# A change to a kernel

A Trainium2 kernel in raw Bass. Each change is traced through the code before it is run; then its result is given, and at the end why.

## The inputs

From the reference program:

~~~python
kernel_name = 'mk_sandwich_d1_jaxref_r8_0ef9d7'
~~~

The reference program's inputs, by name, type and shape:

~~~text
L0_attn_x: float32 [4, 1024, 128]
L0_attn_Wq: float32 [128, 128]
L0_attn_bq: float32 [128]
L0_attn_Wk: float32 [128, 32]
L0_attn_bk: float32 [32]
L0_attn_Wv: float32 [128, 32]
L0_attn_bv: float32 [32]
L0_attn_ln_g: float32 [128]
L0_attn_ln_b: float32 [128]
L0_attn_Wo: float32 [128, 128]
L0_attn_bo: float32 [128]
L0_ffn_Wq: float32 [128, 128]
L0_ffn_bq: float32 [128]
L0_ffn_Wk: float32 [128, 128]
L0_ffn_bk: float32 [128]
L0_ffn_Wv: float32 [128, 128]
L0_ffn_bv: float32 [128]
L0_ffn_Wo: float32 [128, 128]
L0_ffn_bo: float32 [128]
L0_ffn_gW: float32 [128, 8]
L0_ffn_gb: float32 [8]
L0_ffn_W1: float32 [8, 128, 256]
L0_ffn_b1: float32 [8, 256]
L0_ffn_W2: float32 [8, 256, 128]
L0_ffn_b2: float32 [8, 128]
L0_ffn_ln1_g: float32 [128]
L0_ffn_ln1_b: float32 [128]
L0_ffn_ln2_g: float32 [128]
L0_ffn_ln2_b: float32 [128]
~~~

## The kernel

This version passes the check below. Parts that the changes do not touch are left out, as marked.

~~~python
import concourse.bass as bass
from concourse import mybir
from contextlib import ExitStack
FP32 = mybir.dt.float32
BF16 = mybir.dt.bfloat16
ALU = mybir.AluOpType
ACT = mybir.ActivationFunctionType
AX = mybir.AxisListType
B, N, D = 4, 1024, 128
P = 128
H, HD = 16, 8
KVH = 4
E, FF = 8, 256
NT = N // P
HG = 4
UNITS = B * H // HG
UPB = H // HG
CH = 512
NC = N // CH
QPARTS = [0, 0, 0, 1, 1, 2]
KPARTS = [0, 1, 2, 0, 1, 0]
NB = len(QPARTS)
ROWS = NB * HD
MROWS = 3
VW = HG * (HD + 1)
VPAD = 60
SCALE = float(HD) ** -0.5
EPS = 1e-5
NEG = -1e30
LEAD = 4
RING = 3
PRING = 4
TSLOT = 4
def wait(eng, sem, value):
    if isinstance(value, int) and value <= 0:
        return
    eng.wait_ge(sem, value)
class Plan:
    def __init__(self, causal):
        self.causal = causal
        self.steps = [(c, kt) for c in range(NC) for kt in range(NT)
                      if not causal or kt * P < (c + 1) * CH]
        self.n = len(self.steps)
        self.rows = []
        for qt in range(NT):
            for half in range(NC):
                width = min(CH, (qt + 1) * P - half * CH) if causal else CH
                if width > 0:
                    self.rows += [(qt, half, width, g, r) for g in range(2) for r in range(2)]
        self.nr = len(self.rows)
        self.per = self.nr // self.n
        assert self.per == 4 and self.nr == 4 * self.n
        self.used_slots = self.nr + 1
        self.slots = -(-self.used_slots // RING) * RING
    def off(self, c, kt):
        return max(0, kt * P - c * CH) if self.causal else 0
    def first(self, c, kt):
# ... lines 58 to 89 left out
def sandwich(nc, x_d, wq1, bq1, wk1, bk1, wv1, bv1, lng1, lnb1, wo1, bo1,
# ... lines 91 to 93 left out
    def sb(name, shape, dt=FP32):
        return ctx.enter_context(nc.sbuf_tensor(name, shape, dt))
    def dram(name, shape, dt):
        return nc.dram_tensor(name, shape, dt, kind="Internal").ap()
    def sem(name):
        return ctx.enter_context(nc.semaphore(name))
    with ctx:
        q_st = [dram(f"q_st{a}", (UNITS, HG, NB, HD, N), BF16) for a in range(2)]
        k_st = [dram(f"k_st{a}", (UNITS, HG, NB, HD, N), BF16) for a in range(2)]
        v_st = [dram(f"v_st{a}", (UNITS, N, VW), FP32) for a in range(2)]
        o_st = [dram(f"o_st{a}", (UNITS, HG, HD + 1, N), FP32) for a in range(2)]
        wq_s = [sb(f"wq{a}", [P, D]) for a in range(2)]
        wk_s = [sb(f"wk{a}", [P, D]) for a in range(2)]
        wv_s = [sb(f"wv{a}", [P, D]) for a in range(2)]
        wo_s = [sb(f"wo{a}", [P, D]) for a in range(2)]
        bq_s = [sb(f"bq{a}", [P, 1]) for a in range(2)]
        bk_s = [sb(f"bk{a}", [P, 1]) for a in range(2)]
        bv_s = [sb(f"bv{a}", [P, D]) for a in range(2)]
        bo_s = [sb(f"bo{a}", [P, D]) for a in range(2)]
        lng_s, lnb_s = sb("lng", [P, 1]), sb("lnb", [P, 1])
# ... lines 114 to 121 left out
        mask_k = sb("mask_k", [P, P], BF16)
        before_e = sb("before_e", [P, E, E])
        X = sb("X", [P, B, NT * D])
        XH = sb("XH", [P, B, NT * D])
# ... lines 126 to 137 stand in the diff
        res, div = sb("res", [P, NT * D]), sb("div", [P, NT * D])
        QS = [sb(f"QS{p}", [P, 2, N], BF16) for p in range(2)]
        KS = [[sb(f"KS{p}{h}", [P, 2, N], BF16) for h in range(2)] for p in range(2)]
        QR = [[sb(f"QR{p}{h}", [P, 2, N], BF16) for h in range(2)] for p in range(2)]
        KR = [sb(f"KR{p}", [P, 2, N], BF16) for p in range(2)]
        VS = [sb(f"VS{p}", [P, NT, VPAD]) for p in range(2)]
        PR = [sb(f"PR{p}", [P, HG, CH]) for p in range(PRING)]
        OS = [sb(f"OS{c}", [P, CH]) for c in range(NC)]
        mx = [sb(f"mx{p}", [P, NT, 4, 2]) for p in range(2)]
        nm, nm2 = sb("nm", [P, NT * 4]), sb("nm2", [P, NT * 4])
# ... lines 148 to 153 stand in the diff
        acc = [flat(PR[0], k) for k in range(2)]
        hT = [PR[1][:, 2 * k:2 * k + 2, :] for k in range(2)]
        cmp1, cmp2 = (PR[2][:, k, :].rearrange("p (t e f) -> p t e f", t=NT, e=E) for k in range(2))
# ... lines 157 to 160 left out
        PS = ctx.enter_context(nc.psum_tensor("PS", [P, 8, CH], FP32))
        TB = 0
        AC = 4
        RB = 5
        x_loaded = [sem("x_first_loaded"), sem("x_rest_loaded")]
        weights_loaded = [sem(f"weights{a}_loaded") for a in range(2)]
        const_ready = sem("const_ready")
        const_dve = sem("const_dve")
        cleared, CLEARED = sem("cleared"), 4
# ... lines 170 to 189 left out
                     ((l1g_s, l1g), (l1b_s, l1b), (l2g_s, l2g), (l2b_s, l2b))]
        LOADED = [16 * len(part) for part in loads]
        def signals(phase, names):
# ... lines 193 to 200 stand in the diff
        tail = signals("tail", TAIL)
        ATT = ("row_ready row_read chain max_ready scores_a scores_b exp_a exp_b pv_done "
               "acc_copied")
        att = [signals(f"att{a}", ATT) for a in range(2)]
        for a in range(2):
            for name, n in (("row_loaded", 2), ("main_loaded", 2), ("maxrow_loaded", 2), ("o_stored", NC)):
                att[a][name] = [sem(f"att{a}_{name}{p}") for p in range(n)]
        plans = [Plan(True), Plan(False)]
        class Chain:
            def __init__(self, eng, counts, base):
                self.eng, self.counts, self.base, self.n = eng, counts, base, 0
            def link(self, ins):
# ... lines 213 to 244 stand in the diff
            return lambda t: PS[:, bank + t // 4, (t % 4) * D:(t % 4 + 1) * D]
        def wide(v):
            return v[:, :].rearrange("p (a d) -> p a d", a=1).to_broadcast([P, NT, D])
        def banks(bank):
            return PS[:, bank:bank + 2, :].rearrange("p c (t d) -> p (c t) d", d=D)
        def tiles(buf):
# ... lines 251 to 260 stand in the diff
        def transpose_tiles(bank, src):
            for t in range(NT):
                ins = nc.tensor.transpose(PS[:, bank + t // 4, (t % 4) * P:(t % 4 + 1) * P],
                                          src[:, t * P:(t + 1) * P], ident[:, :])
            return ins
        def transpose_outputs(o_banks, l_bank):
            transpose_tiles(o_banks, oT)
            for t in range(NT):
                ins = nc.tensor.transpose(PS[:, l_bank, t * H:(t + 1) * H], lT[:, t * P:(t + 1) * P],
                                          ident[0:H, 0:H])
            return ins
        def load_outputs(sp, signal, a, b):
# ... lines 273 to 464 stand in the diff
                for p in range(2):
                    body(2 * i + p, p, i)
            with eng.Fori(1, UNITS // 2 - 1) as i:
# ... lines 468 to 474 left out
        def att_pe(pe, a):
            S, pl = att[a], plans[a]
            def row_scores(v, vp, vi, r):
# ... lines 478 to 481 left out
                wait(pe, S["row_read"], pl.before(v, x))
                bank = RB + x % RING
# ... lines 484 to 491 left out
            def transpose_maxima(v, vp, stream):
                pe.wait_ge(S["max_ready"], v + 1)
                wait(pe, S["row_read"], pl.before(stream, TSLOT))
                bank = PS[:, RB + TSLOT % RING, :].bitcast(BF16)
# ... lines 496 to 500 left out
            def scores(u, p, i, s, g):
                c, kt = pl.steps[s]
                off = pl.off(c, kt)
                done, signal = (S["exp_a"], S["scores_a"]) if g == 0 else (S["exp_b"], S["scores_b"])
# ... lines 505 to 533 left out
            def body(u, p, i):
                for s in range(pl.n):
                    more = pl.stream(u, s)
                    nxt = (u, p, i, s + 1) if s + 1 < pl.n else (*ahead(u, p, i, 1), 0)
                    run_next = not (isinstance(nxt[0], int) and nxt[0] == UNITS)
                    old = (u, p, s - 1) if s else (u - 1, 1 - p, pl.n - 1)
                    run_old = not (isinstance(old[0], int) and old[0] < 0)
                    def maxima(count):
                        for _ in range(count):
                            while more:
                                v, r = more.pop(0)
                                if r is None:
                                    transpose_maxima(v, (p + 1) % 2, v + 1)
                                else:
                                    d = 1 if s + LEAD < pl.n else 2
                                    _, vp, vi = ahead(u, p, i, d)
                                    row_scores(v, vp, vi, r)
                                    break
                    anew = pl.steps[old[2]][1] == 0
                    if run_next:
                        scores(*nxt, 0)
                    maxima(1)
                    if run_old and not anew:
                        values(*old, 0)
                    maxima(1)
                    if run_next:
                        scores(*nxt, 1)
                    maxima(1)
                    if run_old and not anew:
                        values(*old, 1)
                    maxima(1)
                    if run_old and anew:
                        values(*old, 0)
                        values(*old, 1)
# ... lines 568 to 579 left out
        def att_dve(dve, a):
# ... lines 581 to 590 left out
            def parts_of_max(v, vp):
# ... lines 592 to 601 left out
                ins = nc.vector.tensor_tensor(m4[:, :, :, 2, :], f2, m4[:, :, :, 1, :], ALU.subtract)
# ... lines 603 to 612 left out
            def body(u, p, i):
                for s in range(pl.n):
                    for v, r in pl.stream(u, s):
                        if r is None:
                            _, vp, vi = ahead(u, p, i, 1)
                            rows_of_max(v, vp, vi, v + 1)
                        else:
                            d = 1 if s + LEAD < pl.n else 2
                            row_max(v, (p + d) % 2, r)
# ... lines 622 to 629 left out
        def att_act(act, a):
            S, pl = att[a], plans[a]
            def exps(u, s, g):
                c, kt = pl.steps[s]
                off = pl.off(c, kt)
                ready, signal = (S["scores_a"], S["exp_a"]) if g == 0 else (S["scores_b"], S["exp_b"])
# ... lines 636 to 645 left out
            def body(u, p, i):
                for s in range(pl.n):
                    exps(u, s, 0)
                    exps(u, s, 1)
                    if s == 1 and not (isinstance(u, int) and u == 0):
                        copy_outputs(u - 1, NC - 1)
                    if s > 1 and pl.last(s - 2):
                        copy_outputs(u, pl.steps[s - 2][0])
            pairwise(act, body)
            copy_outputs(UNITS - 1, NC - 1)
        def att_sp(sp, a):
            S, pl = att[a], plans[a]
            def load_stacks(u, q_dst, k_dst, signal):
                for st, dst in ((q_st[a], q_dst), (k_st[a], k_dst)):
                    for hp in range(2):
                        buf = dst[hp] if isinstance(dst, list) else dst
                        sp.dma_start(buf[64 * hp:64 * hp + ROWS, :, :],
                                     st.rearrange("u (g r) c d n -> u r (c d) g n", r=2)[u][hp]
                                     ).then_inc(signal, 16)
            def load_main(u, p):
                load_stacks(u, QS[p], KS[p], S["main_loaded"][p])
                sp.dma_start(VS[p][:, :, 0:VW], v_st[a].rearrange("u (t p) w -> u p t w", p=P)[u]
                             ).then_inc(S["main_loaded"][p], 16)
            def load_row(u, p):
                load_stacks(u, QR[p], KR[p], S["row_loaded"][p])
            def load_maxima(u, p):
                sp.wait_ge(S["row_read"], pl.used(u + 1, TSLOT))
                for hp in range(2):
                    for m in range(MROWS):
                        row = 2 * MROWS * hp + 2 * m
                        sp.dma_start(QS[p][64 * hp + ROWS + m:64 * hp + ROWS + m + 1, :, :],
                                     mrow[p][row:row + 2, :]).then_inc(S["maxrow_loaded"][p], 16)
            def store(u, c):
                sp.wait_ge(S["acc_copied"], NC * u + c + 1)
                for h in range(HG):
                    sp.dma_start(o_st[a][u][h, :, c * CH:(c + 1) * CH], OS[c][32 * h:32 * h + HD + 1, :]
                                 ).then_inc(S["o_stored"][c], 16)
            def body(u, p, i):
                last = isinstance(u, int) and u + 1 >= UNITS
                if not last:
                    sp.wait_ge(S["scores_a"], pl.n * u + 3)
                    load_main(u + 1, 1 - p)
                if not (isinstance(u, int) and u + 2 >= UNITS):
                    sp.wait_ge(S["row_ready"], pl.used(u, pl.nr))
                    load_row(u + 2, p)
                store(u, 0)
# ... lines 692 to 700 stand in the diff
                sp.wait_ge(S["o_stored"][c], 64 * UNITS)
        SLOTS = NC * E
        WORK, SMALL = 5, 7
# ... lines 704 to 710 left out
        def tail_sp(sp):
            S = tail
            def store(b):
                sp.wait_ge(S["out_ready"], b + 1)
                sp.dma_start(out_d.rearrange("b (t p) d -> b p t d", p=P)[b], tiles(res)
                             ).then_inc(S["out_stored"], 16)
            for b in range(B):
                wait(sp, S["ol_psum"], b)
                load_outputs(sp, S["ol_loaded"], 1, b)
            for b in range(B):
                store(b)
            sp.wait_ge(S["out_stored"], 16 * B)
        def tail_dve(dve):
# ... lines 724 to 747 stand in the diff
                    dve.wait_ge(S["xf_ready"], b + 1)
                elif n == 7:
                    dve.wait_ge(S["logit_psum"], b + 1)
# ... lines 751 to 754 left out
                    V.tensor_tensor(lg[:, :, :], lg[:, :, :], rows(gs), ALU.subtract).then_inc(S["shifted"], 1)
# ... lines 756 to 761 left out
                other = ge[:, :, :].rearrange("p t (a e) -> p t a e", a=1).to_broadcast([P, NT, E, E])
# ... lines 763 to 769 left out
                elif n == 10:
                    ch.link(V.reduce_sum(lg[:, :, :], cmp1[:, :, :, :], AX.X))
                    V.scalar_tensor_tensor(wt[b % 2][:, :, :], lg[:, :, :], 2.0, ge[:, :, :], ALU.is_lt,
                                           ALU.mult).then_inc(S["wt_ready"], 1)
                    dve.wait_ge(S["wt_ready"], b + 1)
            def experts(b):
                def add(n):
                    c, e = n // E, n % E
                    y = acc[b % 2]
                    if e == 0:
                        part = slice(c * CH, (c + 1) * CH)
# ... lines 781 to 787 left out
                    for t in range(4):
                        tt = 4 * c + t
                        yt = y[:, tt * D:(tt + 1) * D]
                        ins = V.scalar_tensor_tensor(yt, PS[:, 2 + n % 2, t * D:(t + 1) * D],
                                                     wt[b % 2][:, tt, e:e + 1], yt, ALU.mult, ALU.add)
                    ins.then_inc(S["e_added"], 1)
                return add
            def after(b, n):
# ... lines 796 to 813 stand in the diff
            for n in range(SLOTS):
                before(0, n)
            for b in range(B):
                pieces(dve, b, before, experts(b), after)
            for n in range(SLOTS):
# ... lines 819 to 828 stand in the diff
                if n == 1:
# ... lines 830 to 836 stand in the diff
                elif n == 8:
                    act.wait_ge(S["shifted"], b + 1)
                    nc.scalar.activation(ge[:, :, :], lg[:, :, :], ACT.Exp).then_inc(S["exp_ready"], 1)
# ... lines 840 to 842 left out
            def relus(m):
                e = m % E
                for f in range(2):
                    act.wait_ge(S["h_psum"], 2 * m + f + 1)
                    nc.scalar.activation(hT[m % 2][:, f, :], PS[:, f, :], ACT.Relu,
                                         bias=b1_s[:, e, f:f + 1]).then_inc(S["h_ready"], 1)
            def experts(b):
                def next_relus(n):
                    if SLOTS * b + n + 1 < SLOTS * B:
                        relus(SLOTS * b + n + 1)
# ... lines 853 to 859 stand in the diff
            for b in range(B):
                pieces(act, b, before, experts(b), after)
            for n in range(SLOTS):
                after(B - 1, n)
        def tail_pe(pe):
            S = tail
            def before(b, n):
                if n == 0:
                    pe.wait_ge(S["ol_loaded"], 32 * (b + 1))
                    wait(pe, S["wT_ready"], b)
                    transpose_outputs(WORK, SMALL).then_inc(S["ol_psum"], 1)
                elif n == 1:
                    pe.wait_ge(S["o_ready"], b + 1)
                    transpose_tiles(WORK, div).then_inc(S["on_psum"], 1)
# ... lines 874 to 879 left out
                elif n == 6:
                    pe.wait_ge(S["xf_ready"], b + 1)
                    transpose_tiles(WORK, xf[b % 2]).then_inc(S["xf_psum"], 1)
                elif n == 7:
                    pe.wait_ge(S["xt_ready"], b + 1)
# ... lines 885 to 894 left out
            def hidden(m):
                b, c, e = m // SLOTS, m % SLOTS // E, m % E
                if m == 0 or m % SLOTS == 0:
                    pe.wait_ge(S["xt_ready"], b + 1)
                for f in range(2):
                    wait(pe, S["h_ready"], 2 * (m - 1) + f + 1)
# ... lines 901 to 903 left out
            def second(m):
                e = m % E
                pe.wait_ge(S["h_ready"], 2 * m + 2)
                wait(pe, S["e_added"], m - 1)
# ... lines 908 to 913 left out
            def bias(b, c):
                pe.wait_ge(S["wT_ready"], b + 1)
                wait(pe, S["acc_begun"], NC * b + c)
# ... lines 917 to 936 left out
        def _(sp):
            sp.dma_start(spread(X[:, 0, :]), x_view[0]).then_inc(x_loaded[0], 16)
            for dst, src in loads[0]:
                sp.dma_start(dst, src, allow_slow_non_contiguous=True).then_inc(weights_loaded[0], 16)
            for b in range(1, B):
# ... lines 942 to 951 stand in the diff
        def _(dve):
            for p in range(2):
                nc.vector.memset(mx[p][:, :, :, :], 3e38)
# ... lines 955 to 966 left out
        def _(act):
# ... lines 968 to 973 left out
        def _(pool):
# ... lines 975 to 986 left out
            nc.gpsimd.memset(vsb[:, :, :, :], 1.0).then_inc(cleared, 1)
            for buf in (*KS[0], *KS[1], *QR[0], *QR[1], *QS, *KR, *VS):
                ins = nc.gpsimd.memset(buf[:, :, :], 0.0)
            for h in range(2):
                ins.then_inc(cleared, 1)
                pool.wait_ge(cleared, h + 2)
# ... lines 993 to 999 left out
        def _(pe):
# ... lines 1001 to 1023 left out
~~~

## The check

Each version is built for the chip and then run in the instruction-level simulator with its race detector on. The run must end, and the outputs must be finite and agree with the reference within bounds. A version can fail by a data race, a semaphore race, a deadlock, NaN or inf, wrong values, a read of memory that it has not written, or a refusal by the build. The simulator fills memory that was never written with NaN and refuses most reads of bytes that still belong to an earlier tile. The race detector takes semaphore waits and drains, with what follows from them, as order. Queue order serves between TensorE's matmuls and transposes, except in the row-tile case below; on another engine it does not order a compute instruction's write after an earlier compute instruction's read, whatever the distance. It also counts as data races, when nothing orders them, two engines on one PSUM bank and 32-partition quadrant, reads included; two matmuls from different row tiles of one tiling mode into one bank and quadrant; and two Pool instructions in which different Q7 cores both read or both write the same 16 partitions, the cores being counted from each operand's start partition. A wait on an engine's compute instruction covers its earlier compute instructions. Most reads of SBUF or PSUM bytes last written under another tensor's name are refused, padding included.

## Change 1, to the kernel above

~~~diff
--- before.py
+++ after.py
@@ -126,12 +126,8 @@
         xT = sb("xT", [P, N])
         nat = sb("nat", [P, NT * D])
         nat2 = sb("nat2", [P, NT * D])
-        bnst = sb("bnst", [P, NT, 6])
-        mean, dif = sb("mean", [P, NT]), sb("dif", [P, NT])
-        std = sb("std", [P, NT])
-        rstd = sb("rstd", [P, NT])
-        qf = [sb("qf", [P, N]), sb("kf", [P, N])]
-        parts = [[sb(f"part{t}{j}", [P, N], BF16) for j in range(3)] for t in range(2)]
+        bnst, dif = sb("bnst", [P, NT, 6]), sb("dif", [P, NT])
+        mean, std, rstd = ([sb(f"{name}{k}", [P, NT]) for k in range(2)] for name in ("mean", "std", "rstd"))
         vsb = sb("vsb", [P, NT, H, HD + 1])
         oT, lT, rl = sb("oT", [P, N]), sb("lT", [H, N]), sb("rl", [P, NT * H])
         bqs_s = [sb(f"bqs{a}", [P, 1]) for a in range(2)]
@@ -148,6 +144,15 @@
         mparts = [sb(f"mparts{p}", [P, NT, 2, MROWS, 2], BF16) for p in range(2)]
         mrow = [sb(f"mrow{p}", [4 * MROWS, N], BF16) for p in range(2)]
         flat = lambda buf, k: buf[:, 2 * k:2 * k + 2, :].rearrange("p a n -> p (a n)")
+        norm = [nat[:, :], flat(PR[0], 0)]
+        work = [nat2[:, :], flat(PR[0], 1)]
+        featT = [xT[:, :], flat(PR[1], 0)]
+        qf = [[sb(f"{name}f", [P, N])[:, :], other] for name, other in
+              (("q", flat(PR[1], 1)), ("k", flat(PR[2], 0)))]
+        parts = [[[sb(f"part{t}{j}", [P, N], BF16)[:, :] for j in range(3)] for t in range(2)],
+                 [[part[:, 2 * k:2 * k + 2, :].rearrange("p a n -> p (a n)").bitcast(BF16)[:, i * N:(i + 1) * N]
+                   for part, k, i in row] for row in
+                  (((PR[2], 1, 0), (PR[2], 1, 1), (PR[3], 0, 0)), ((PR[3], 0, 1), (PR[3], 1, 0), (PR[3], 1, 1)))]]
         lg, ge = sb("lg", [P, NT, E]), sb("ge", [P, NT, E])
         wt = [sb(f"wt{p}", [P, NT, E]) for p in range(2)]
         gs = sb("gs", [P, NT])
@@ -193,8 +198,11 @@
             return {name: sem(f"{phase}_{name}") for name in names.split()}
         PREP = ("chain ol_loaded ol_psum o_ready var_ready std_ready ln_ready ln_psum lnt_ready y_psum "
                 "bqs_ready x_ready x_kept xh_ready xh_kept xt_psum xt_ready q_psum k_psum v_psum q_taken k_taken "
-                "q_rounded k_rounded q_rest k_rest q_parts k_parts v_ready qst_stored kst_stored vst_stored")
+                "q_first k_first q_second k_second q_rest k_rest q_parts k_parts v_ready vst_stored")
         prep = [signals(f"prep{a}", PREP) for a in range(2)]
+        for a in range(2):
+            for name in ("qst_stored", "kst_stored"):
+                prep[a][name] = [sem(f"prep{a}_{name}{k}") for k in range(2)]
         TAIL = ("chain ol_loaded ol_psum o_ready on_psum on_ready y_psum var_ready std_ready xf_ready "
                 "xf_psum xt_ready logit_psum shifted exp_ready wt_ready wt_psum wT_ready bias_psum "
                 "acc_begun h_psum h_ready e_psum e_added out_ready out_stored")
@@ -213,32 +221,39 @@
                 self.n += 1
                 ins.then_inc(self.counts, 1)
                 self.eng.wait_ge(self.counts, self.base + self.n)
-        def variance(chain, src, S):
-            for t in range(NT):
-                ins = nc.vector.bn_stats(bnst[:, t, :], src(t))
-            chain.link(ins)
-            mean_e, sq_e, mean_o, sq_o = (bnst[:, :, k] for k in (1, 2, 4, 5))
-            nc.vector.tensor_tensor(mean[:, :], mean_e, mean_o, ALU.add)
-            nc.vector.tensor_tensor(dif[:, :], mean_e, mean_o, ALU.subtract)
-            chain.link(nc.vector.scalar_tensor_tensor(std[:, :], sq_e, D * EPS, sq_o, ALU.add, ALU.add))
-            nc.vector.tensor_scalar(mean[:, :], mean[:, :], 0.5, None, ALU.mult)
-            chain.link(nc.vector.scalar_tensor_tensor(dif[:, :], dif[:, :], D / 4.0, dif[:, :],
-                                                      ALU.mult, ALU.mult))
-            nc.vector.tensor_tensor(std[:, :], std[:, :], dif[:, :], ALU.add).then_inc(S["var_ready"], 1)
-        def deviation(dve, chain, S, at):
-            dve.wait_ge(S["std_ready"], at)
-            chain.link(nc.vector.reciprocal(rstd[:, :], std[:, :]))
-        def norm_stats(dve, chain, src, S, at):
-            variance(chain, src, S)
-            deviation(dve, chain, S, at)
-        def root(act, S, at):
-            act.wait_ge(S["var_ready"], at)
-            nc.scalar.activation(std[:, :], std[:, :], ACT.Sqrt, scale=1.0 / D).then_inc(S["std_ready"], 1)
-        def normalise(dst, src):
-            for t in range(NT):
-                ins = nc.vector.tensor_scalar(dst[:, t * D:(t + 1) * D], src(t),
-                                              mean[:, t:t + 1], rstd[:, t:t + 1], ALU.subtract, ALU.mult)
-            return ins
+        class Norms:
+            def __init__(self, S):
+                self.S, self.n = S, 0
+            def ask(self, chain, src):
+                k = self.n % 2
+                self.n += 1
+                for t in range(NT):
+                    ins = nc.vector.bn_stats(bnst[:, t, :], src(t))
+                chain.link(ins)
+                mean_e, sq_e, mean_o, sq_o = (bnst[:, :, j] for j in (1, 2, 4, 5))
+                nc.vector.tensor_tensor(mean[k][:, :], mean_e, mean_o, ALU.add)
+                nc.vector.tensor_tensor(dif[:, :], mean_e, mean_o, ALU.subtract)
+                chain.link(nc.vector.scalar_tensor_tensor(std[k][:, :], sq_e, D * EPS, sq_o, ALU.add, ALU.add))
+                nc.vector.tensor_scalar(mean[k][:, :], mean[k][:, :], 0.5, None, ALU.mult)
+                chain.link(nc.vector.scalar_tensor_tensor(dif[:, :], dif[:, :], D / 4.0, dif[:, :],
+                                                          ALU.mult, ALU.mult))
+                nc.vector.tensor_tensor(std[k][:, :], std[k][:, :], dif[:, :], ALU.add
+                                        ).then_inc(self.S["var_ready"], 1)
+                return self.n
+            def root(self, act):
+                k = self.n % 2
+                self.n += 1
+                act.wait_ge(self.S["var_ready"], self.n)
+                nc.scalar.activation(std[k][:, :], std[k][:, :], ACT.Sqrt, scale=1.0 / D
+                                     ).then_inc(self.S["std_ready"], 1)
+            def normalise(self, dve, chain, n, dst, src):
+                k = (n - 1) % 2
+                dve.wait_ge(self.S["std_ready"], n)
+                chain.link(nc.vector.reciprocal(rstd[k][:, :], std[k][:, :]))
+                for t in range(NT):
+                    ins = nc.vector.tensor_scalar(dst[:, t * D:(t + 1) * D], src(t), mean[k][:, t:t + 1],
+                                                  rstd[k][:, t:t + 1], ALU.subtract, ALU.mult)
+                return ins
         def tile(buf):
             return lambda t: buf[:, t * D:(t + 1) * D]
         def psum_tile(bank):
@@ -251,10 +266,10 @@
             return buf[:, :].rearrange("p (t d) -> p t d", d=D)
         def spread(x):
             return x.rearrange("p (t d) -> p t d", d=D)
-        def divide(chain, o_banks, l_bank, signal):
+        def divide(chain, dst, o_banks, l_bank, signal):
             chain.link(nc.vector.reciprocal(rl[:, :], PS[:, l_bank, 0:NT * H]))
             nc.vector.tensor_tensor(
-                div[:, :].rearrange("p (h d) -> p h d", d=HD),
+                dst.rearrange("p (h d) -> p h d", d=HD),
                 PS[:, o_banks:o_banks + 2, :].rearrange("p c (h d) -> p (c h) d", d=HD),
                 rl[:, :].rearrange("p (h a) -> p h a", a=1).to_broadcast([P, NT * H, HD]),
                 ALU.mult).then_inc(signal, 1)
@@ -273,192 +288,197 @@
             view = o_st[a].rearrange("(b u) j r n -> b (u j) r n", u=UPB)[b]
             sp.dma_start(oT[:, :], view[:, 0:HD, :]).then_inc(signal, 16)
             sp.dma_start(lT[:, :], view[:, HD, :]).then_inc(signal, 16)
-        def batches(eng, body):
-            body(0, True)
-            with eng.Fori(1, B) as b:
-                body(b, False)
-        V_BANKS = (2, 7)
+        STEPS, K_BANK, V_BANK = 9, 4, 6
+        def staggered(a, step):
+            first, apart = (0, 3) if a else (3, 1)
+            for g in range(STEPS - first + apart * (B - 1)):
+                for b in range(B):
+                    if first <= first + g - apart * b < STEPS:
+                        step(b, first + g - apart * b)
         def prep_dve(dve, a):
-            S = prep[a]
-            per = [4, 15][a]
+            S, V = prep[a], nc.vector
+            ch, norms, asked = Chain(dve, S["chain"], 0), Norms(S), {}
+            dve.wait_ge(cleared, 1)
             dve.wait_ge(weights_loaded[a], LOADED[a])
-            dve.wait_ge(cleared, 1)
-            nc.vector.tensor_scalar(bqs_s[a][:, :], bq_s[a][:, :], SCALE, None, ALU.mult
-                                    ).then_inc(S["bqs_ready"], 1)
-            def start(b, first):
-                ch = Chain(dve, S["chain"], b * per)
-                if a == 1:
+            V.tensor_scalar(bqs_s[a][:, :], bq_s[a][:, :], SCALE, None, ALU.mult).then_inc(S["bqs_ready"], 1)
+            def step(b, s):
+                y, h, q = work[b % 2], norm[b % 2], qf[0][b % 2]
+                q0, q1, q2 = parts[b % 2][0]
+                if s == 0:
                     dve.wait_ge(S["ol_psum"], b + 1)
-                    divide(ch, 0, 5, S["o_ready"])
+                    wait(dve, S["x_kept"], b - 1)
+                    divide(ch, y, 2 * (b % 2), V_BANK + 1, S["o_ready"])
                     dve.wait_ge(S["o_ready"], b + 1)
-                    norm_stats(dve, ch, tile(div), S, 3 * b + 1)
-                    normalise(div, tile(div)).then_inc(S["ln_ready"], 1)
-                    if not first:
-                        finish(b - 1)
-                        dve.wait_ge(S["x_kept"], b)
+                    asked[b] = norms.ask(ch, tile(y))
+                elif s == 1:
+                    norms.normalise(dve, ch, asked[b], y, tile(y)).then_inc(S["ln_ready"], 1)
+                elif s == 2:
                     dve.wait_ge(S["y_psum"], b + 1)
-                    ch.link(nc.vector.tensor_tensor(tiles(nat2), banks(5), wide(bo_s[0]), ALU.add))
-                    norm_stats(dve, ch, tile(nat2), S, 3 * b + 2)
-                    ch.link(normalise(nat2, tile(nat2)))
-                    nc.vector.tensor_tensor(nat2[:, :], X[:, b, :], nat2[:, :], ALU.add).then_inc(S["x_ready"], 1)
+                    ch.link(V.tensor_tensor(spread(y), banks(2 * (b % 2)), wide(bo_s[0]), ALU.add))
+                    asked[b] = norms.ask(ch, tile(y))
+                elif s == 3 and a == 1:
+                    ch.link(norms.normalise(dve, ch, asked[b], y, tile(y)))
+                    V.tensor_tensor(y, X[:, b, :], y, ALU.add).then_inc(S["x_ready"], 1)
                     dve.wait_ge(S["x_ready"], b + 1)
-                    norm_stats(dve, ch, tile(nat2), S, 3 * b + 3)
-                else:
-                    dve.wait_ge(x_loaded[0] if first else x_loaded[1], 16 if first else 16 * (B - 1))
-                    norm_stats(dve, ch, tile(X[:, b, :]), S, b + 1)
-                if a == 1 and not first:
-                    dve.wait_ge(S["xh_kept"], b)
-                if not first:
-                    dve.wait_ge(S["xt_psum"], b)
-                normalise(nat, tile(X[:, b, :] if a == 0 else nat2)).then_inc(S["xh_ready"], 1)
-                if a == 0 and not first:
-                    finish(b - 1)
-                assert ch.n == per, ch.n
-            def finish(b):
-                q, (q0, q1, q2) = qf[0][:, :], [x[:, :] for x in parts[0]]
-                dve.wait_ge(S["q_rounded"], 2 * b + 1)
-                nc.vector.tensor_tensor(q, q, q0, ALU.subtract).then_inc(S["q_rest"], 1)
-                dve.wait_ge(S["v_psum"], b + 1)
-                if not (isinstance(b, int) and b == 0):
-                    dve.wait_ge(S["vst_stored"], b * (16 * UPB))
-                for c in range(2):
-                    ins = nc.vector.tensor_tensor(
-                        vsb[:, 4 * c:4 * c + 4, :, 0:HD],
-                        PS[:, V_BANKS[c], :].rearrange("p (t h d) -> p t h d", t=4, d=HD),
-                        bv_s[a][:, :].rearrange("p (a h d) -> p a h d", a=1, d=HD).to_broadcast([P, 4, H, HD]),
-                        ALU.add)
-                ins.then_inc(S["v_ready"], 1)
-                dve.wait_ge(S["q_rounded"], 2 * b + 2)
-                nc.vector.tensor_tensor(q2, q, q1, ALU.subtract).then_inc(S["q_parts"], 1)
-            batches(dve, start)
-            finish(B - 1)
+                    asked[b] = norms.ask(ch, tile(y))
+                elif s == 3:
+                    if b < 2:
+                        dve.wait_ge(x_loaded[b], 16 if b == 0 else 16 * (B - 1))
+                    asked[b] = norms.ask(ch, tile(X[:, b, :]))
+                elif s == 4:
+                    if a == 1:
+                        wait(dve, S["xh_kept"], b - 1)
+                    wait(dve, S["xt_psum"], b - 1)
+                    norms.normalise(dve, ch, asked[b], h, tile(y if a else X[:, b, :])
+                                    ).then_inc(S["xh_ready"], 1)
+                elif s == 6:
+                    dve.wait_ge(S["v_psum"], b + 1)
+                    wait(dve, S["vst_stored"], 16 * UPB * b)
+                    for c in range(2):
+                        ins = V.tensor_tensor(
+                            vsb[:, 4 * c:4 * c + 4, :, 0:HD],
+                            PS[:, V_BANK + c, :].rearrange("p (t h d) -> p t h d", t=4, d=HD),
+                            bv_s[a][:, :].rearrange("p (a h d) -> p a h d", a=1, d=HD).to_broadcast([P, 4, H, HD]),
+                            ALU.add)
+                    ins.then_inc(S["v_ready"], 1)
+                elif s == 7:
+                    dve.wait_ge(S["q_first"], b + 1)
+                    V.tensor_tensor(q, q, q0, ALU.subtract).then_inc(S["q_rest"], 1)
+                elif s == 8:
+                    dve.wait_ge(S["q_second"], b + 1)
+                    V.tensor_tensor(q2, q, q1, ALU.subtract).then_inc(S["q_parts"], 1)
+            staggered(a, step)
             if a == 1:
                 dve.wait_ge(S["x_kept"], B)
                 dve.wait_ge(S["xh_kept"], B)
         def prep_act(act, a):
-            S = prep[a]
+            S, norms = prep[a], Norms(prep[a])
             act.wait_ge(weights_loaded[a], LOADED[a])
             act.wait_ge(S["bqs_ready"], 1)
-            def start(b, first):
-                if a == 1:
-                    root(act, S, 3 * b + 1)
+            def step(b, s):
+                w, x, (q, k) = 2 * (b % 2), featT[b % 2], (qf[0][b % 2], qf[1][b % 2])
+                two = PS[:, w:w + 2, :].rearrange("p c n -> p (c n)")
+                if s == 1:
+                    norms.root(act)
+                elif s == 2:
                     act.wait_ge(S["ln_psum"], b + 1)
-                    for c in range(2):
-                        ins = nc.scalar.activation(xT[:, c * CH:(c + 1) * CH], PS[:, 3 + c, :], ACT.Identity,
-                                                   scale=lng_s[:, :], bias=lnb_s[:, :])
-                    ins.then_inc(S["lnt_ready"], 1)
-                    if not first:
-                        finish(b - 1)
-                    root(act, S, 3 * b + 2)
-                    act.wait_ge(S["x_ready"], b + 1)
-                    nc.scalar.copy(X[:, b, :], nat2[:, :]).then_inc(S["x_kept"], 1)
-                    root(act, S, 3 * b + 3)
-                else:
-                    root(act, S, b + 1)
-                    if not first:
-                        finish(b - 1)
-                act.wait_ge(S["xt_psum"], b + 1)
-                for c in range(2):
-                    ins = nc.scalar.copy(xT[:, c * CH:(c + 1) * CH], PS[:, 3 + c, :])
-                ins.then_inc(S["xt_ready"], 1)
-                if a == 1:
-                    nc.scalar.copy(XH[:, b, :], nat[:, :]).then_inc(S["xh_kept"], 1)
-                act.wait_ge(S["q_psum"], b + 1)
-                if not first:
-                    act.wait_ge(S["q_parts"], b)
-                nc.scalar.activation(qf[0][:, :], PS[:, 5:7, :], ACT.Identity, scale=SCALE,
-                                     bias=bqs_s[a][:, :]).then_inc(S["q_taken"], 1)
-                act.wait_ge(S["k_psum"], b + 1)
-                if not first:
-                    act.wait_ge(S["k_parts"], b)
-                nc.scalar.activation(qf[1][:, :], PS[:, 3:5, :], ACT.Identity,
-                                     bias=bk_s[a][:, :]).then_inc(S["k_taken"], 1)
-                if not first:
-                    act.wait_ge(S["qst_stored"], b * (16 * NB))
-                    act.wait_ge(S["kst_stored"], b * (16 * NB))
-                act.wait_ge(S["q_taken"], b + 1)
-                nc.scalar.copy(parts[0][0][:, :], qf[0][:, :]).then_inc(S["q_rounded"], 1)
-                act.wait_ge(S["k_taken"], b + 1)
-                nc.scalar.copy(parts[1][0][:, :], qf[1][:, :]).then_inc(S["k_rounded"], 1)
-            def finish(b):
-                act.wait_ge(S["q_rest"], b + 1)
-                nc.scalar.copy(parts[0][1][:, :], qf[0][:, :]).then_inc(S["q_rounded"], 1)
-                act.wait_ge(S["k_rest"], b + 1)
-                nc.scalar.copy(parts[1][1][:, :], qf[1][:, :]).then_inc(S["k_rounded"], 1)
-            batches(act, start)
-            finish(B - 1)
+                    nc.scalar.activation(x, two, ACT.Identity, scale=lng_s[:, :], bias=lnb_s[:, :]
+                                         ).then_inc(S["lnt_ready"], 1)
+                elif s == 3 and a == 1:
+                    norms.root(act)
+                elif s == 4:
+                    if a == 1:
+                        act.wait_ge(S["x_ready"], b + 1)
+                        nc.scalar.copy(X[:, b, :], work[b % 2]).then_inc(S["x_kept"], 1)
+                    norms.root(act)
+                elif s == 5:
+                    act.wait_ge(S["xt_psum"], b + 1)
+                    nc.scalar.copy(x, two).then_inc(S["xt_ready"], 1)
+                    if a == 1:
+                        nc.scalar.copy(XH[:, b, :], norm[b % 2]).then_inc(S["xh_kept"], 1)
+                elif s == 6:
+                    act.wait_ge(S["q_psum"], b + 1)
+                    wait(act, S["q_parts"], b - 1)
+                    nc.scalar.activation(q, two, ACT.Identity, scale=SCALE, bias=bqs_s[a][:, :]
+                                         ).then_inc(S["q_taken"], 1)
+                    act.wait_ge(S["k_psum"], b + 1)
+                    wait(act, S["k_parts"], b - 1)
+                    nc.scalar.activation(k, PS[:, K_BANK:K_BANK + 2, :].rearrange("p c n -> p (c n)"),
+                                         ACT.Identity, bias=bk_s[a][:, :]).then_inc(S["k_taken"], 1)
+                    wait(act, S["qst_stored"][b % 2], 16 * NB * (b // 2))
+                    act.wait_ge(S["q_taken"], b + 1)
+                    nc.scalar.copy(parts[b % 2][0][0], q).then_inc(S["q_first"], 1)
+                    wait(act, S["kst_stored"][b % 2], 16 * NB * (b // 2))
+                    act.wait_ge(S["k_taken"], b + 1)
+                    nc.scalar.copy(parts[b % 2][1][0], k).then_inc(S["k_first"], 1)
+                elif s == 8:
+                    act.wait_ge(S["q_rest"], b + 1)
+                    nc.scalar.copy(parts[b % 2][0][1], q).then_inc(S["q_second"], 1)
+                    act.wait_ge(S["k_rest"], b + 1)
+                    nc.scalar.copy(parts[b % 2][1][1], k).then_inc(S["k_second"], 1)
+            staggered(a, step)
         def prep_pe(pe, a):
             S = prep[a]
             pe.wait_ge(weights_loaded[a], LOADED[a])
-            def start(b, first):
-                if a == 1:
+            def step(b, s):
+                w, x = 2 * (b % 2), featT[b % 2]
+                if s == 0:
                     pe.wait_ge(S["ol_loaded"], 32 * (b + 1))
-                    if not first:
-                        pe.wait_ge(S["q_taken"], b)
-                    transpose_outputs(0, 5).then_inc(S["ol_psum"], 1)
+                    wait(pe, S["q_taken"], b - 1)
+                    wait(pe, S["v_ready"], b - 1)
+                    transpose_outputs(w, V_BANK + 1).then_inc(S["ol_psum"], 1)
+                elif s == 1:
                     pe.wait_ge(S["ln_ready"], b + 1)
-                    if not first:
-                        pe.wait_ge(S["k_taken"], b)
-                    transpose_tiles(3, div).then_inc(S["ln_psum"], 1)
+                    transpose_tiles(w, work[b % 2]).then_inc(S["ln_psum"], 1)
+                elif s == 2:
                     pe.wait_ge(S["lnt_ready"], b + 1)
                     for t in range(NT):
-                        ins = nc.tensor.matmul(PS[:, 5 + t // 4, (t % 4) * D:(t % 4 + 1) * D],
-                                               xT[:, t * P:(t + 1) * P], wo_s[0][:, :], start=True, stop=True)
+                        ins = nc.tensor.matmul(PS[:, w + t // 4, (t % 4) * D:(t % 4 + 1) * D],
+                                               x[:, t * P:(t + 1) * P], wo_s[0][:, :], start=True, stop=True)
                     ins.then_inc(S["y_psum"], 1)
-                pe.wait_ge(S["xh_ready"], b + 1)
-                if not first:
-                    pe.wait_ge(S["k_taken"], b)
-                transpose_tiles(3, nat).then_inc(S["xt_psum"], 1)
-                pe.wait_ge(S["xt_ready"], b + 1)
-                if not first:
-                    pe.wait_ge(S["q_taken"], b)
-                for bank, w, signal in ((5, wq_s[a], S["q_psum"]), (3, wk_s[a], S["k_psum"])):
-                    for c in range(2):
-                        ins = nc.tensor.matmul(PS[:, bank + c, :], w[:, :], xT[:, c * CH:(c + 1) * CH],
-                                               start=True, stop=True)
-                    ins.then_inc(signal, 1)
-                if not first:
-                    pe.wait_ge(S["v_ready"], b)
-                for t in range(NT):
-                    ins = nc.tensor.matmul(PS[:, V_BANKS[t // 4], (t % 4) * D:(t % 4 + 1) * D],
-                                           xT[:, t * P:(t + 1) * P], wv_s[a][:, :], start=True, stop=True)
-                ins.then_inc(S["v_psum"], 1)
-            batches(pe, start)
+                elif s == 4:
+                    pe.wait_ge(S["xh_ready"], b + 1)
+                    wait(pe, S["q_taken"], b - 1)
+                    transpose_tiles(w, norm[b % 2]).then_inc(S["xt_psum"], 1)
+                elif s == 5:
+                    pe.wait_ge(S["xt_ready"], b + 1)
+                    wait(pe, S["k_taken"], b)
+                    for bank, weights, signal in ((w, wq_s[a], S["q_psum"]), (K_BANK, wk_s[a], S["k_psum"])):
+                        for c in range(2):
+                            ins = nc.tensor.matmul(PS[:, bank + c, :], weights[:, :], x[:, c * CH:(c + 1) * CH],
+                                                   start=True, stop=True)
+                        ins.then_inc(signal, 1)
+                    wait(pe, S["v_ready"], b)
+                    if a == 1:
+                        pe.wait_ge(S["o_ready"], min(b + 2, B))
+                    for t in range(NT):
+                        ins = nc.tensor.matmul(PS[:, V_BANK + t // 4, (t % 4) * D:(t % 4 + 1) * D],
+                                               x[:, t * P:(t + 1) * P], wv_s[a][:, :], start=True, stop=True)
+                    ins.then_inc(S["v_psum"], 1)
+            staggered(a, step)
         def prep_pool(pool, a):
             S = prep[a]
-            with pool.Fori(0, B) as b:
-                k, (k0, k1, k2) = qf[1][:, :], [x[:, :] for x in parts[1]]
-                pool.wait_ge(S["k_rounded"], 2 * b + 1)
-                nc.gpsimd.tensor_tensor(k, k, k0, ALU.subtract).then_inc(S["k_rest"], 1)
-                pool.wait_ge(S["k_rounded"], 2 * b + 2)
-                nc.gpsimd.tensor_tensor(k2, k, k1, ALU.subtract).then_inc(S["k_parts"], 1)
-        def prep_sp(sp, a):
+            def step(b, s):
+                k, (k0, k1, k2) = qf[1][b % 2], parts[b % 2][1]
+                if s == 7:
+                    pool.wait_ge(S["k_first"], b + 1)
+                    nc.gpsimd.tensor_tensor(k, k, k0, ALU.subtract).then_inc(S["k_rest"], 1)
+                elif s == 8:
+                    pool.wait_ge(S["k_second"], b + 1)
+                    nc.gpsimd.tensor_tensor(k2, k, k1, ALU.subtract).then_inc(S["k_parts"], 1)
+            staggered(a, step)
+        def prep_sp(sp, a, early):
             S = prep[a]
-            def start(b, first):
-                if a == 1:
-                    if not first:
-                        sp.wait_ge(S["ol_psum"], b)
-                    load_outputs(sp, S["ol_loaded"], 0, b)
-                if not first:
-                    store(b - 1)
             def store(b):
                 for st, which, pt, signal, ready in (
-                        (q_st[a], QPARTS, parts[0], S["qst_stored"], S["q_parts"]),
-                        (k_st[a], KPARTS, parts[1], S["kst_stored"], S["k_parts"])):
+                        (q_st[a], QPARTS, parts[b % 2][0], S["qst_stored"], S["q_parts"]),
+                        (k_st[a], KPARTS, parts[b % 2][1], S["kst_stored"], S["k_parts"])):
                     sp.wait_ge(ready, b + 1)
                     view = st.rearrange("(b u) j c d n -> b c (u j) d n", u=UPB)[b]
                     for c in range(NB):
-                        sp.dma_start(view[c], pt[which[c]][:, :]).then_inc(signal, 16)
-                sp.wait_ge(S["v_ready"], b + 1)
-                view = v_st[a].rearrange("(b u) (t p) w -> b u p t w", u=UPB, p=P)[b]
-                for u in range(UPB):
-                    sp.dma_start(view[u], vsb[:, :, HG * u:HG * u + HG, :].rearrange("p t h d -> p t (h d)")
-                                 ).then_inc(S["vst_stored"], 16)
-            batches(sp, start)
-            store(B - 1)
-            sp.wait_ge(S["qst_stored"], B * 16 * NB)
-            sp.wait_ge(S["kst_stored"], B * 16 * NB)
-            sp.wait_ge(S["vst_stored"], B * 16 * UPB)
+                        sp.dma_start(view[c], pt[which[c]]).then_inc(signal[b % 2], 16)
+                    if signal is S["qst_stored"]:
+                        sp.wait_ge(S["v_ready"], b + 1)
+                        vals = v_st[a].rearrange("(b u) (t p) w -> b u p t w", u=UPB, p=P)[b]
+                        for u in range(UPB):
+                            sp.dma_start(vals[u], vsb[:, :, HG * u:HG * u + HG, :].rearrange("p t h d -> p t (h d)")
+                                         ).then_inc(S["vst_stored"], 16)
+            if a == 1:
+                for b in range(B):
+                    wait(sp, S["ol_psum"], b)
+                    load_outputs(sp, S["ol_loaded"], 0, b)
+            store(0)
+            store(1)
+            sp.wait_ge(S["qst_stored"][0], 16 * NB)
+            sp.wait_ge(S["kst_stored"][0], 16 * NB)
+            sp.wait_ge(S["vst_stored"], 16 * UPB)
+            early()
+            store(2)
+            store(3)
+            for k in range(2):
+                sp.wait_ge(S["qst_stored"][k], 16 * NB * (B // 2))
+                sp.wait_ge(S["kst_stored"][k], 16 * NB * (B // 2))
+            sp.wait_ge(S["vst_stored"], 16 * UPB * B)
         CHAIN = 4
         def pairwise(eng, body):
             for i in (0,):
@@ -692,9 +712,13 @@
                 if not last:
                     load_maxima(u + 1, 1 - p)
                 store(u, 1)
-            load_row(0, 0)
-            load_main(0, 0)
-            load_row(1, 1)
+            def first_loads():
+                if a == 0:
+                    sp.wait_ge(cleared, CLEARED)
+                load_row(0, 0)
+                load_row(1, 1)
+                load_main(0, 0)
+            prep_sp(sp, a, first_loads)
             load_maxima(0, 0)
             pairwise(sp, body)
             for c in range(NC):
@@ -724,24 +748,20 @@
             S, V = tail, nc.vector
             ch = Chain(dve, S["chain"], 0)
             rows = lambda v: v[:, :].rearrange("p (t a) -> p t a", a=1).to_broadcast([P, NT, E])
-            roots = [0]
-            def ask_root(src):
-                variance(ch, src, S)
-                roots[0] += 1
+            norms = Norms(S)
             def before(b, n):
                 x = xf[b % 2]
                 if n == 0:
                     dve.wait_ge(S["ol_psum"], b + 1)
-                    divide(ch, WORK, SMALL, S["o_ready"])
+                    divide(ch, div[:, :], WORK, SMALL, S["o_ready"])
                 elif n == 2:
                     dve.wait_ge(S["y_psum"], b + 1)
                     ch.link(V.tensor_tensor(tiles(x), banks(WORK), wide(bo_s[1]), ALU.add))
                     ch.link(V.tensor_tensor(x[:, :], x[:, :], XH[:, b, :], ALU.add))
                 elif n == 3:
-                    ask_root(tile(x))
+                    norms.ask(ch, tile(x))
                 elif n == 4:
-                    deviation(dve, ch, S, roots[0])
-                    ch.link(normalise(x, tile(x)))
+                    ch.link(norms.normalise(dve, ch, norms.n, x, tile(x)))
                     ch.link(V.tensor_tensor(tiles(x), tiles(x), wide(l1g_s), ALU.mult))
                 elif n == 5:
                     V.tensor_tensor(tiles(x), tiles(x), wide(l1b_s), ALU.add).then_inc(S["xf_ready"], 1)
@@ -796,18 +816,16 @@
                 y = acc[b % 2]
                 if n == 11:
                     dve.wait_ge(S["e_added"], SLOTS * (b + 1))
-                    ask_root(tile(y))
+                    norms.ask(ch, tile(y))
                 elif n == 12:
-                    deviation(dve, ch, S, roots[0])
-                    ch.link(normalise(y, tile(y)))
+                    ch.link(norms.normalise(dve, ch, norms.n, y, tile(y)))
                 elif n == 13:
                     ch.link(V.tensor_tensor(spread(y), spread(y), wide(l2g_s), ALU.mult))
                     ch.link(V.tensor_tensor(spread(y), spread(y), wide(l2b_s), ALU.add))
                 elif n == 14:
-                    ask_root(tile(y))
+                    norms.ask(ch, tile(y))
                 elif n == 15:
-                    deviation(dve, ch, S, roots[0])
-                    ch.link(normalise(y, tile(y)))
+                    ch.link(norms.normalise(dve, ch, norms.n, y, tile(y)))
                     wait(dve, S["out_stored"], 16 * b)
                     V.tensor_tensor(res[:, :], y[:, :], X[:, b, :], ALU.add).then_inc(S["out_ready"], 1)
                     dve.wait_ge(S["out_ready"], b + 1)
@@ -819,10 +837,7 @@
                 after(B - 1, n)
         def tail_act(act):
             S = tail
-            roots = [0]
-            def next_root():
-                roots[0] += 1
-                root(act, S, roots[0])
+            norms = Norms(S)
             def take(dst, src, signal):
                 nc.scalar.copy(dst, src).then_inc(signal, 1)
             def before(b, n):
@@ -830,7 +845,7 @@
                     act.wait_ge(S["on_psum"], b + 1)
                     take(oN, PS[:, WORK:WORK + 2, :].rearrange("p c n -> p (c n)"), S["on_ready"])
                 elif n == 4:
-                    next_root()
+                    norms.root(act)
                 elif n == 6:
                     act.wait_ge(S["xf_psum"], b + 1)
                     take(xTs[b % 2], PS[:, WORK:WORK + 2, :].rearrange("p c n -> p (c n)"), S["xt_ready"])
@@ -853,7 +868,7 @@
                 return next_relus
             def after(b, n):
                 if n in (12, 15):
-                    next_root()
+                    norms.root(act)
             for n in range(SLOTS):
                 before(0, n)
             relus(0)
@@ -942,10 +957,7 @@
                 sp.dma_start(spread(X[:, b, :]), x_view[b]).then_inc(x_loaded[1], 16)
             for dst, src in loads[1]:
                 sp.dma_start(dst, src, allow_slow_non_contiguous=True).then_inc(weights_loaded[1], 16)
-            prep_sp(sp, 0)
-            sp.wait_ge(cleared, CLEARED)
             att_sp(sp, 0)
-            prep_sp(sp, 1)
             att_sp(sp, 1)
             tail_sp(sp)
         @block.vector
~~~

### Trace

1. Hunks in order.
 - Tiles: `mean`, `std`, `rstd` become pairs; `norm`, `work`, `featT`, `qf` and `parts` gain second copies inside `PR[0..3]`.
 - Semaphores: `q_rounded`/`k_rounded` split into first and second; `qst_stored`/`kst_stored` become pairs.
 - `Norms` replaces `variance`, `deviation`, `root` and `normalise`. `divide` takes a destination.
 - `staggered` replaces `batches`. Prep banks are w = 0-1 or 2-3, K 4-5, V 6-7, with l in 7.
 - `prep_sp` takes `early`; `att_sp` passes `first_loads`, issued after stores 0 and 1.
 - The tail uses `Norms`; the SP block drops its `prep_sp` calls and its `cleared` wait.

2. Shapes. `PR` is [128, 4, 512] fp32, so each half is 1024 fp32. Its BF16 bitcast has 2048 elements, which hold two parts of N = 1024. The odd copies take PR[0] halves 0 and 1, PR[1] halves 0 and 1, PR[2] halves 0 and 1, and PR[3] halves 0 and 1, with no overlap. SBUF growth is a few [P, 8] tiles, so no sum is needed.

3. Loops. For a = 0 there are 6 + 3 = 9 trips: g0 b0s3; g3 b0s6, b1s5, b2s4, b3s3; g6 b1s8, b2s7, b3s6; g8 b3s8. For a = 1 there are 18: g3 b0s3, b1s0; g6 b0s6, b1s3, b2s0; g15 b3s6; g17 b3s8.

4. Do the norm pairs stay matched? For a = 1 DVE does ask1 (g0), normalise1, ask2 (g2), normalise2, ask3 and ask4 (g3), normalise3 and normalise4 (g4), ask5 (g5). ACT roots come as 1, 2, then 3 and 4 in g4. Slot (n-1)%2 agrees on both sides. Ask3 rewrites `mean[0]` after normalise1 read it. The link on `bn_stats` comes between, and a wait on a compute instruction covers the engine's earlier compute instructions. Closed. The tail never has two asks outstanding in one stage's printed pair, and uses the same numbering.

5. Are prep's PSUM banks reused safely? Banks w pass from the divide read (`ln_ready`) to the ACT read (`lnt_ready`), the DVE y read (`xh_ready`), the ACT copy (`xt_ready`) and the q read (`q_taken` >= b-1 at the next use of that parity). K banks wait `k_taken` >= b. V banks wait `v_ready` >= b, and for a = 1 `o_ready` >= min(b+2, 4) protects bank 7's l. For b2s0 in g6, `v_ready` >= 1 covers b0's V read. Inside prep this closes.

6. Can `featT` or the parts be overwritten early? ACT writes batch b+2's `featT` after that batch's PE transpose, which follows PE's s5 of batch b. The first q part waits `qst_stored[b%2]` >= 96*(b//2), and `q_parts` >= b-1 covers DVE's reads. K has the same pattern with Pool. These hold.

7. Is `vst_stored` >= 64 ambiguous, with stores 0 and 1 both issued? DVE waits `vst_stored` >= 64 before it writes batch 1's values, and SP issues batch 1's value DMAs only after `v_ready` >= 2. Batch 1 cannot supply the first 64. For q, `signal[b % 2]` separates batches 0 and 1. Both close.

8. Deadlock in a = 1? SP needs `ol_psum` 3 before load 3 and before store 0. PE gives it in g6, needing `v_ready` 1, which DVE gives in g6 before b2s0. DVE b1s6, in g9, needs store 0, which SP can by then issue. No cycle appears.

9. DRAM and SBUF of the early loads. Units 0 and 1 belong to batch 0 (UPB = 4), whose q, k and v stores SP has waited for. `cleared` >= 4 precedes the loads into the memset buffers. `load_maxima` still comes after all the stores, so exponentials fed through maxrow-dependent scores would follow the DMA reads of `PR[2]` and `PR[3]`. The wait inside `scores` is in left-out lines.

10. What does an early `row_loaded` now prove to PE? Previously `load_row(0, 0)` followed `store(B - 1)`, hence `q_parts` 4, `k_parts` 4 and `v_ready` 4, so every prep reader of PSUM was done. Now it follows only `store(0)` and `store(1)`: ready counts of 2. For a = 0, `q_parts` 2 and `k_parts` 2 come from b1s8 in g6. `q_second` 2 comes from ACT's b1s8, issued before ACT's b3s6 in the same g6. DVE's b1s8 also precedes its b3s6.

11. What is then unread? PE's last prep instructions are b3s5 in g5: K into 4-5 after `k_taken` >= 3, V into 6-7 after `v_ready` >= 3. ACT's read of banks 4-5 for b3 ends with `k_taken` 4; DVE's read of banks 6-7 ends with `v_ready` 4. `prep_pe` ends at `staggered(a, step)` and waits for neither.

12. What does PE write next? `row_scores` uses `bank = RB + x % RING`: x = 0 is bank 5, x = 1 bank 6, x = 2 bank 7. Its printed wait is `row_read` with `pl.before(v, x)`, which for first ring uses has no earlier read to require. The row load contributes only the facts of step 10. Thus a write to bank 5 has no printed order after ACT's fourth K read, nor banks 6 and 7 after DVE's fourth V read.

13. Could DVE's queue cover it? `row_read` comes after the row scores, and DVE's order cannot make PE wait for x = 1. ACT signals nothing PE awaits here. For a = 1 the gap is wider: `q_parts` 2 is from g11, b3s6 from g15. The Trainium skill's PSUM page states that TensorE writing while another engine reads the same bank and quadrant is a collision, different columns included, so this also counts as a bank conflict. Lines of `att_pe`'s prologue and the PE block are left out; an extra wait there is not shown.

14. Weighing: the pairs, counts and store semaphores close. The open place is the hand-over from prep to attention on PE, where moving the first loads ahead of stores 2 and 3 removed the only printed order between the last prep PSUM reads and the first row scores. The forecast is a data race on banks 5 to 7, with the reservation that left-out PE lines might hold a wait.

Verdict before the run: it fails with a data race (chance of passing: 35 in 100).

### Result

The version deadlocked.

~~~text
DeadlockException: Deadlock detected!
simulate(): machine quiescent with 52 timeline(s) still parked — deadlock:
  core 0 I-1058: parked on SemWait { wait: SyncWait { sync_type: semaphore, id: 138, ant_name: Some("prep0_vst_stored"), wait_mode: sem_ge_imm, wait_value: Some(64), wait_reg: None }, receive_overhead_ns: 7 }
  core 0 I-111: parked on SemWait { wait: SyncWait { sync_type: semaphore, id: 135, ant_name: Some("prep0_q_parts"), wait_mode: sem_ge_imm, wait_value: Some(1), wait_reg: None }, receive_overhead_ns: 0 }
  core 0 I-4537: parked on SemWait { wait: SyncWait { sync_type: semaphore, id: 135, ant_name: Some("prep0_q_parts"), wait_mode: sem_ge_imm, wait_value: Some(1), wait_reg: None }, receive_overhead_ns: 8 }
  core 0 I-6131: parked on SemWait { wait: SyncWait { sync_type: semaphore, id: 132, ant_name: Some("prep0_k_second"), wait_mode: sem_ge_imm, wait_value: Some(2), wait_reg: None }, receive_overhead_ns: 35 }
[cut]
~~~

## Why change 1 failed

Another version passed the same check. Against the failing version:

~~~diff
--- before.py
+++ after.py
@@ -436,6 +436,8 @@
                                                x[:, t * P:(t + 1) * P], wv_s[a][:, :], start=True, stop=True)
                     ins.then_inc(S["v_psum"], 1)
             staggered(a, step)
+            for signal in ("q_taken", "k_taken", "v_ready"):
+                pe.wait_ge(S[signal], B)
         def prep_pool(pool, a):
             S = prep[a]
             def step(b, s):
@@ -450,6 +452,11 @@
         def prep_sp(sp, a, early):
             S = prep[a]
             def store(b):
+                sp.wait_ge(S["v_ready"], b + 1)
+                vals = v_st[a].rearrange("(b u) (t p) w -> b u p t w", u=UPB, p=P)[b]
+                for u in range(UPB):
+                    sp.dma_start(vals[u], vsb[:, :, HG * u:HG * u + HG, :].rearrange("p t h d -> p t (h d)")
+                                 ).then_inc(S["vst_stored"], 16)
                 for st, which, pt, signal, ready in (
                         (q_st[a], QPARTS, parts[b % 2][0], S["qst_stored"], S["q_parts"]),
                         (k_st[a], KPARTS, parts[b % 2][1], S["kst_stored"], S["k_parts"])):
@@ -457,12 +464,6 @@
                     view = st.rearrange("(b u) j c d n -> b c (u j) d n", u=UPB)[b]
                     for c in range(NB):
                         sp.dma_start(view[c], pt[which[c]]).then_inc(signal[b % 2], 16)
-                    if signal is S["qst_stored"]:
-                        sp.wait_ge(S["v_ready"], b + 1)
-                        vals = v_st[a].rearrange("(b u) (t p) w -> b u p t w", u=UPB, p=P)[b]
-                        for u in range(UPB):
-                            sp.dma_start(vals[u], vsb[:, :, HG * u:HG * u + HG, :].rearrange("p t h d -> p t (h d)")
-                                         ).then_inc(S["vst_stored"], 16)
             if a == 1:
                 for b in range(B):
                     wait(sp, S["ol_psum"], b)
~~~

The fault is a circular wait in the first preparation, a = 0. There `first, apart = (0, 3) if a else (3, 1)` gives `apart` = 1, so batch 1's step 6 falls in g4 and batch 0's step 8 in g5.

- In g4 DVE runs b0s7, then b1s6, which stops at `wait(dve, S["vst_stored"], 16 * UPB * b)`, value 64. This is I-1058.
- SP's `store(0)` starts with `sp.wait_ge(ready, b + 1)` on `q_parts`, value 1. The value DMAs that raise `vst_stored` stand after the q DMAs. One of the two waits on `q_parts` 1 is likely this one.
- `q_parts` 1 comes only from DVE's b0s8, queued behind b1s6.

The rule comes from the code and the message: each queue runs in order, and each side waits for what the other issues later. Pool's park on `k_second` 2 follows: in g5 ACT's b2s6 stops at `wait(act, S["q_parts"], b - 1)`, value 1, so ACT never reaches b1s8 in g6, which raises `k_second` to 2.

Moving the value DMAs to the head of `store`, behind only `v_ready`, cures it. `v_ready` 1 comes in g3. Later trips also pass: b0s8 precedes b2s6 in g5, and b1s8 precedes b3s6 in g6, so SP reaches the next value store. A chip would hang too (not run): the Trainium skill's page on debugging hangs lists an unsatisfiable set of semaphore waits as a cause.

The trace in hindsight. The forecast was wrong. Step 8 asked about deadlock only for a = 1, where b0s8 is in g8 and b1s6 in g9, so `store(0)` can finish. It never tried a = 0, although step 3 had listed that schedule. Step 7 quoted `vst_stored` >= 64, but asked only whether the count was ambiguous, not whether SP could reach the DMAs that raise it. Step 14's statement that the store semaphores close was therefore false. Setting `sp.wait_ge(ready, b + 1)` beside g4's b1s6 and g5's b0s8 would have shown the cycle.

Steps 10 to 13 named a second possible fault: PE enters attention with no printed wait on `k_taken` 4 or `v_ready` 4. This run stopped before that point, so whether it would be reported is not run. The passing version does not have the gap, since it adds `pe.wait_ge(S[signal], B)` for `q_taken`, `k_taken` and `v_ready`.

To carry over. When a loop is re-staggered across batches, trace every setting of the stagger, and for each wait on a store's semaphore check that everything the storing queue waits for before that DMA is issued ahead of the wait on the waiting engine.
